# A change to a kernel

A Trainium2 kernel in raw Bass. Each change is traced through the code before it is run; then its result is given, and at the end why.

## The inputs

The reference program's inputs, by name, type and shape:

~~~text
L0_attn_x: float32 [2, 1024, 512]
L0_attn_Wq: float32 [512, 512]
L0_attn_bq: float32 [512]
L0_attn_Bq: float32 [16, 512]
L0_attn_Aq: float32 [512, 16]
L0_attn_Wk: float32 [512, 512]
L0_attn_bk: float32 [512]
L0_attn_Bk: float32 [16, 512]
L0_attn_Ak: float32 [512, 16]
L0_attn_Wv: float32 [512, 512]
L0_attn_bv: float32 [512]
L0_attn_Bv: float32 [16, 512]
L0_attn_Av: float32 [512, 16]
L0_attn_Wo: float32 [512, 512]
L0_attn_bo: float32 [512]
L0_attn_Bo: float32 [16, 512]
L0_attn_Ao: float32 [512, 16]
L0_ffn_Wg: float32 [512, 8]
L0_ffn_W1: float32 [8, 512, 704]
L0_ffn_W3: float32 [8, 512, 704]
L0_ffn_W2: float32 [8, 704, 512]
L0_ffn_sw1: float32 [512, 704]
L0_ffn_sw3: float32 [512, 704]
L0_ffn_sw2: float32 [704, 512]
~~~

## The kernel

This version passes the check below. Parts that the changes do not touch are left out, as marked.

~~~python
from contextlib import ExitStack
import concourse.bass as bass
from concourse import mybir
F32 = mybir.dt.float32
FR = mybir.dt.float32r
BF16 = mybir.dt.bfloat16
U32 = mybir.dt.uint32
ACT = mybir.ActivationFunctionType
ALU = mybir.AluOpType
AX = mybir.AxisListType
P = 128
B, L, D = 2, 1024, 512
T = B * L
NT = T // P
DC = D // P
HEADS = 16
HD = D // HEADS
HG = P // HD
NG = HEADS // HG
RANK = 16
LORA = 8.0 / RANK
SCALE = float(HD) ** -0.5
HALF = 512
KC = L // P
E = 8
CAP = T // E
F = 704
# ... lines 28 to 34 stand in the diff
    def __init__(self, nc, start, end):
        self.nc, self.at, self.end = nc, start, end
    def __call__(self, name, shape, dt):
        size = mybir.dt.size(dt)
        for n in shape[1:]:
            size *= n
        t = self.nc.alloc_sbuf_tensor_at(name, shape, dt, offset=self.at)
        self.at += (size + 31) // 32 * 32
        assert self.at <= self.end, (name, self.at, self.end)
        return t
class Chain:
    def __init__(self, eng, sem, base=0):
        self.eng, self.sem, self.base, self.k = eng, sem, base, 0
    def __call__(self, ins):
        ins.then_inc(self.sem, 1)
# ... lines 50 to 69 left out
LAST_EVEN = ("m vl mm mlm mm om e mm m pmi "
             "- pm mpmqm ipm v mp p pp mmm q "
             "vivv p - rpi pnhq p vv - pz qpp "
             "p v")
LAST_ODD = ("- - - - - vle - pi - - "
            "oq pp ipvi i - qp p - pp n "
            "vv - pq p - - php vvp z pq "
            "pp lvve")
HALVES = 4 * NG
ZERO_HALVES = (2, 6)
SUMS = [7] * (HALVES - 3) + [6, 7, 6]
def adds(n):
    return sum(2 * (k - 1) for k in SUMS[:n])
def lates(n):
    return sum(KC - k for k in SUMS[:n])
# ... lines 85 to 90 stand in the diff
PRO_PROJ = [(1, 0), (1, 1), (0, 0), (0, 1), (1, 0), (1, 1), (0, 0)]
def half_order(slot, last):
    if last and slot:
        text = (LAST_FIRST, LAST_EVEN, LAST_ODD)[slot - 1]
    else:
        text = ODD if slot % 2 else EVEN
    return [() if word == "-" else tuple(word) for word in text.split()]
def half_uses(slot, last):
    odd = slot % 2
    if last and slot:
        uses = smax_uses(1, EARLY[1]) + smax_uses(2, 0, LAST_EARLY) if slot == 1 else smax_uses(1, LAST_EARLY)
    else:
        uses = smax_uses(1, EARLY[odd]) + smax_uses(2, 0, EARLY[1 - odd])
    order = []
    for work in half_order(slot, last):
        for w in work:
            if w == "m":
                order.append(uses.pop(0))
            elif w == "r":
# ... lines 110 to 122 left out
        before = len(PRO_USES) if self.first else n_uses(h + 3, last and h > 0)
        self.before = before
# ... lines 125 to 154 left out
def emit(nc, ctx, x, W, bias, bo, Bm, Am, Wg, W1, W3, W2, sw1, sw3, sw2, out):
    sems = {}
    def sem(name):
        if name not in sems:
            sems[name] = ctx.enter_context(nc.semaphore(name))
        return sems[name]
    bank = [ctx.enter_context(nc.psum_tensor(f"bank{i}", [P, 512], F32))[:] for i in range(8)]
    work, score_bank = bank[0:WORK], bank[WORK:WORK + SCORE]
    pj, ov, dn = bank[5:8]
    wt_d = nc.dram_tensor("wt_d", [4, 2, P, DC, D], F32).ap()
    v_d = nc.dram_tensor("v_d", [T, D], F32).ap()
    attn_d = nc.dram_tensor("attn_d", [2, D, T], F32).ap()
    xd_d = nc.dram_tensor("xd_d", [E * CAP, D], F32).ap()
    gate_d = nc.dram_tensor("gate_d", [E * CAP, 1], F32).ap()
    oe_d = nc.dram_tensor("oe_d", [E * CAP, D], F32).ap()
# ... lines 170 to 175 left out
    ident = keep("ident", [P, P], F32)
    ones32 = keep("ones32", [P, HD], F32)
    zeros = keep("zeros", [P, D // 8], F32)
# ... lines 179 to 183 left out
    plane = [[att(f"plane_{m}{s}", [P, L], FR) for s in ("hi", "lo")] for m in "qk"]
    Wsl = att("Wsl", [P, 2, 2, DC, P], FR)
    V = [att(f"V{i}", [P, KC, P], F32) for i in range(2)]
    small_at = att.at
    bcol = att("bcol", [P, 2], F32)
# ... lines 189 to 195 left out
    Ks.append(att("Ks1", [P, HG, L], FR))
    prob = [att(f"prob{i}", [P, HG, HALF], F32) for i in range(RING)]
    sum_at = att.at - RING * HG * HALF * 4
    psum = att("psum", [P, HG, HALF], F32)
    stp = Arena(nc, overlay, att.at)
    w_raw = [stp(f"w_raw{i}", [P, DC, D], F32) for i in range(2)]
    xin = [stp(f"xin{i}", [P, D], F32) for i in range(4)]
    fresh = Arena(nc, small_at - V_BYTES * 2, small_at)
    xin += [fresh(f"xin{i}", [P, D], F32) for i in range(4, 8)]
    w_stage = [[stp(f"w_stage{i}{s}", [P, D], FR) for s in ("hi", "lo")] for i in range(2)]
    wv = [stp(f"wv{s}", [P, DC, D], FR) for s in ("hi", "lo")]
    bv_bc = stp("bv_bc", [P, D], F32)
    v_sb = [stp(f"v_sb{i}", [P, D], F32) for i in range(2)]
    bs = stp("bs", [P, 4, D], FR)
    as_ = stp("as_", [P, 4, D], FR)
# ... lines 211 to 217 stand in the diff
    freed = early.at
    at = [[early(f"at{i}{s}", [P, DC, P], FR) for s in ("hi", "lo")] for i in range(4)]
    wo = [early(f"wo{s}", [P, DC, D], FR) for s in ("hi", "lo")]
    xr = [early(f"xr{i}", [P, D], F32) for i in range(4)]
    early_end = early.at
    bo_bc = early("bo_bc", [P, D], F32)
    wg_raw = early("wg_raw", [P, DC, E], F32)
    st6 = early("st6", [P, NT, 6], F32)
    mv = early("mv", [P, NT, 2], F32)
    ln_v, ln_s, ln_r, ln_t, ln_scale, ln_shift = (early(f"ln_{n}", [P, NT], F32) for n in ("v", "s", "r", "t", "scale", "shift"))
    mid = Arena(nc, small_at - V_BYTES, overlay)
    raw2 = [mid(f"raw2_{i}", [P, D], F32) for i in range(2)]
    r3 = {n: mid(f"r3_{n}", [P, NT, E], F32) for n in ("lg", "d", "ex", "c", "oh", "s0", "s1", "io")}
    r2 = {n: mid(f"r2_{n}", [P, NT], F32) for n in ("mx", "sm", "gate", "em", "ps", "keep", "flat", "t")}
    tri = mid("tri", [P, P], BF16)
# ... lines 233 to 237 left out
    ln2_v, ln2_s, ln2_r, ln2_t, ln2_scale, ln2_shift = (mid(f"ln2_{n}", [P, NT], F32) for n in ("v", "s", "r", "t", "scale", "shift"))
    gate_sb = mid("gate_sb", [P, E * CAP // P], F32)
    wide = Arena(nc, overlay, sum_at)
    rows_b = wide("rows_b", [P, NT // 2, D], F32)
# ... lines 242 to 245 left out
    xdi = [late(f"xdi{i}", [P, D], F32) for i in range(2)]
    late_at = late.at
    w13 += [[late(f"w13_{c}{s}", [P, 2 if c < FC - 1 else 1, DC, P], FR) for s in ("hi", "lo")] for c in (4, 5)]
    gate = Arena(nc, late_at, late.at)
    wgp = [gate(f"wgp{s}", [P, DC, P], FR) for s in ("hi", "lo")]
    lgT = gate("lgT", [E, T], F32)
    ffn = Arena(nc, freed, early_end)
    w2 = [ffn(f"w2{s}", [P, FC, D], FR) for s in ("hi", "lo")]
    sa = [ffn(f"sa{i}", [P, 512], F32) for i in range(2)]
    hid = [[ffn(f"hid{i}{s}", [P, 512], FR) for s in ("hi", "lo")] for i in range(2)]
    oe_sb = [ffn(f"oe_sb{i}", [P, D], F32) for i in range(2)]
    last_hid = xdi[0][:].bitcast(FR)
    block = ctx.enter_context(nc.Block())
    def score_at(v, i):
        if v.n == HALVES - 1:
            return (score_bank + work)[i % (SCORE + WORK)]
        return score_bank[i % SCORE]
    def f32(ap):
# ... lines 264 to 269 stand in the diff
        k = (n - 1) * DC + dc
        return (k % 4, k // 4) if n < 3 else (k % 2, 2 + (k - 2 * DC) // 2)
    def x1_bank(t):
        return bank[(2, 3, 5)[t % 3]]
    def o_bank(t):
        return pj if t < NT // 2 else bank[(0, 1, 4)[t % 3]]
    def cols(i, j):
        return bass.ds(i * 512 + j * P, P)
    def slot_cols(k, j):
        return slice(k * CAP + j * P, k * CAP + (j + 1) * P)
    def up_cols(wd, c):
        return wd.rearrange("(c p) h -> p c h", p=P)[:, :, c * P:min((c + 1) * P, F)]
    @block.sync
    def _(sp):
# ... lines 284 to 290 stand in the diff
        def load_w(n):
# ... lines 292 to 299 stand in the diff
        def store_w(n):
            for dc in range(DC):
                i, _ = staged(n, dc)
# ... lines 303 to 326 stand in the diff
            dst, parts = ((Qs[b], (0, 1, 0)), (Ks[b], (0, 0, 1)))[m]
            for hh in (2 * pair, 2 * pair + 1):
                for r, s in enumerate(parts):
                    sp.dma_start(f32(dst[32 * r:32 * r + 32, hh, :]),
                                 f32(plane[m][s][32 * hh:32 * hh + 32, :])).then_inc(sem(f"{'qk'[m]}_stack_{pair}"), 16)
        def put_mrow(b, hf, need):
            sp.wait_ge(sem("wk_done"), need)
            for hh in range(HG):
                sp.dma_start(f32(Qs[b][96:97, hh, hf * HALF:(hf + 1) * HALF]),
                             f32(mrow[4 * hh:4 * hh + 4, :])).then_inc(sem("mrow_ld"), 16)
        def next_mrow(v):
            if ("mrow",) in v.uses:
                put_mrow((v.slot + 1) % 4 // 2, 1 - v.hf, value(v.number(v.find(("mrow",)) + 1)))
        def stack_unit(b, k_need, q_need, v=None):
            sp.wait_ge(sem("pj_done"), k_need)
            stack(b, 1, 0)
            sp.wait_ge(sem("pj_done"), q_need)
            stack(b, 0, 0)
            if v is not None:
# ... lines 346 to 355 stand in the diff
            sp.wait_ge(sem(f"v_st{i}"), 16 * NT // 4)
        sp.wait_ge(sem("x_t"), NT)
        load_v(0, 0)
        store_w(3)
        put_mrow(0, 0, PRO_USES.index(("mrow",)) + 1)
        def half(v):
            if v.proj and v.slot % 2 == 0:
                stack_unit(1 - v.b, value(v.projected()), value(v.projected(1)), v)
                c, used = value(v.g * P + (v.h // 4 * P + v.b * P)), value(v.halves(KC))
                if v.first:
                    for i in range(2):
                        sp.wait_ge(sem(f"v_st{i}"), 16 * NT // 2)
                else:
                    sp.wait_ge(sem("pv_done"), used)
                load_v(1 - v.b, c)
            elif v.proj and v.slot == 1:
                c, need = value((v.g + 1) * P), value(v.projected())
                sp.wait_ge(sem("pj_done"), need)
                load_slot(c)
# ... lines 375 to 394 left out
        def clear(i):
# ... lines 396 to 399 left out
            sp.dma_start(xd_d.rearrange("(p n) (a b) -> p (n a) b", p=P, a=8)[:, i * n * 8:(i + 1) * n * 8, :],
                         zeros[:].unsqueeze(1).to_broadcast([P, n * 8, D // 8])).then_inc(sem("xd_zero"), 16)
        def load_wo():
            for m in "qk":
                for pair in range(HG // 2):
                    sp.wait_ge(sem(f"{m}_stack_{pair}"), 2 * NG * 96)
            for i in range(2):
                sp.wait_ge(sem(f"w_st{i}"), 32 * 4)
            for s in range(2):
                sp.dma_start(f32(wo[s][:]), wt_d[3, s]).then_inc(sem("wo_ld"), 16)
# ... lines 410 to 412 left out
        def load_bo(v):
            sp.wait_ge(sem("pv_done"), v.halves(KC))
            sp.dma_start(bo_bc[:], bo.rearrange("(o d) -> o d", o=1).to_broadcast([P, D])).then_inc(sem("bo_ld"), 16)
# ... lines 416 to 428 left out
        def store(v):
# ... lines 430 to 432 left out
            for s, part in enumerate((f32(attn_hi[:]), attn_sb[hf][:])):
                sp.dma_start(attn_d[s][bass.ds(r, P), b * L + hf * HALF:b * L + (hf + 1) * HALF],
# ... lines 435 to 470 left out
        def load_slots(e):
            for j in range(2):
# ... lines 473 to 476 left out
                sp.dma_start(xdi[j][:], xd_d[bass.ds(r, P), :]).then_inc(sem(f"xd_ld{j}"), 16)
        def expert_weights(e):
            return [w[bass.ds(e, 1)].rearrange("o a b -> (o a) b") for w in (W1, W3, W2)]
# ... lines 480 to 497 left out
            if t < 14:
                sp.wait_ge(sem("out_rdy"), t + 1)
            else:
                sp.wait_ge(sem("out_rdy_v"), t - 13)
            sp.dma_start(out_rows[t * P:(t + 1) * P, :], rows(t)).then_inc(sem("out_st"), 16)
        sp.wait_ge(sem("out_st"), 16 * NT)
    @block.gpsimd
    def _(po):
        po.memset(ident[:], 0.0).then_inc(sem("blank"), 1)
        po.memset(ones32[:], 1.0).then_inc(sem("const"), 1)
        po.memset(zeros[:], 0.0).then_inc(sem("zeros"), 1)
        po.wait_ge(sem("blank"), 1)
        po.affine_select(out=ident[:], in_=ident[:], compare_op=ALU.not_equal, fill=1.0, base=0,
                         pattern=[[-1, P]], channel_multiplier=1).then_inc(sem("const"), 1)
# ... lines 512 to 522 stand in the diff
        t = V_FIRST
        for w in "".join(PRO_ORDER.split()):
            if w == "a":
                store_v(t)
                t += 1
        for i in range(2):
            po.wait_ge(sem(f"w_st{i}"), 32 * 4)
        po.memset(f32(Ks[1][96:97, :, :]), 1.0).then_inc(sem("ks_ones"), 1)
        po.wait_ge(sem("ks_ones"), 2)
        def sums(n):
            if n:
                po.wait_ge(sem("den_done"), n)
            for kc in range(1, SUMS[n]):
                for p in range(2):
                    pr = slice(2 * p, 2 * p + 2)
# ... lines 538 to 563 left out
        po.affine_select(out=tri[:], in_=tri[:], compare_op=ALU.is_ge, fill=0.0, base=0,
                         pattern=[[1, P]], channel_multiplier=-1).then_inc(sem("rt_const"), 1)
# ... lines 566 to 570 left out
        for t in range(NT):
            po.indirect_dma_start(out=xd_d, out_offset=bass.IndirectOffsetOnAxis(ap=sidx[:, t:t + 1], axis=0),
# ... lines 573 to 575 left out
        for t in range(NT):
            po.indirect_dma_start(out=gate_d, out_offset=bass.IndirectOffsetOnAxis(ap=sidx[:, t:t + 1], axis=0),
                                  in_=r2["gate"][:, t:t + 1], in_offset=None, bounds_check=E * CAP - 1,
                                  oob_is_err=False).then_inc(sem("gate_put"), 16)
        def store_oe(e):
            for i in range(2):
                po.wait_ge(sem("oe_rdy"), e * 2 + (i + 3))
                po.dma_start(oe_d[bass.ds(e * CAP + i * P, P), :], oe_sb[i][:]).then_inc(sem(f"oe_st{i}"), 16)
# ... lines 584 to 588 left out
        for t in range(NT):
            po.indirect_dma_start(out=rows(t), out_offset=None, in_=oe_d,
                                  in_offset=bass.IndirectOffsetOnAxis(ap=sidx[:, t:t + 1], axis=0),
                                  bounds_check=E * CAP - 1, oob_is_err=False,
                                  compute_op=ALU.add).then_inc(sem(f"all_added{t}"), 16)
    @block.tensor
    def _(pe):
        def split3(dst, lhs, rhs):
            for dc in range(DC):
                for k, (a, b) in enumerate(SPLIT):
                    mm = nc.tensor.matmul(dst, lhs(a, dc), rhs(b, dc), start=dc == 0 and k == 0,
                                          stop=dc == DC - 1 and k == 2)
            return mm
        def turn(dst, src):
            for c in range(DC):
                mm = nc.tensor.transpose(dst[:, c * P:(c + 1) * P], src[:, c * P:(c + 1) * P], ident[:])
# ... lines 605 to 615 stand in the diff
            pe.wait_ge(sem("b_lo"), n + 1)
            pe.wait_ge(sem(f"w_ld{n % 2}"), 16 * (n // 2 + 1))
            for dc in range(start, stop):
                k = n * DC + dc
                dst = w_bank(k)
                if k >= 2:
                    pe.wait_ge(sem("w_lo"), k - 1)
                for oc in range(DC):
                    nc.tensor.matmul(dst[:, oc * P:(oc + 1) * P], w_raw[n % 2][:, oc, dc * P:(dc + 1) * P],
                                     ident[:], start=oc == 0, stop=False, is_transpose=True)
                mm = nc.tensor.matmul(dst, bs[0:RSTACK, m, dc * P:(dc + 1) * P], as_[0:RSTACK, m, :],
                                      start=False, stop=True)
                mm.then_inc(sem("w_mm"), 1)
# ... lines 629 to 634 stand in the diff
        def make_v(t, quarters=range(DC)):
# ... lines 636 to 641 stand in the diff
                for k, (a, p) in enumerate(SPLIT):
                    mm = nc.tensor.matmul(bank[6 + t % 2], xT[a][:, dc, t * P:(t + 1) * P], wv[p][:, dc, :],
# ... lines 644 to 659 stand in the diff
                if n is not None:
                    pe.wait_ge(sem("pj_done"), n)
            cols = slice(b * L + ph * HALF, b * L + (ph + 1) * HALF)
            for dc in quarters:
                for k, (a, p) in enumerate(SPLIT):
                    mm = nc.tensor.matmul(pj, Wsl[:, m, a, dc, :], xT[p][:, dc, cols], start=dc == 0 and k == 0,
                                          stop=dc == DC - 1 and k == 2)
            if DC - 1 in quarters:
                mm.then_inc(sem("pj_full"), 1)
        def use(j, kind, slot, nm_need):
            dst = work[j % WORK]
            if kind[0] == "smax":
                _, ahead, hh, qt, part = kind
                b, hf = (slot + ahead) % 4 // 2, (slot + ahead) % 2
                q0 = hf * HALF + qt * P
                mm = nc.tensor.matmul(dst, Qs[b][0:96, hh, q0:q0 + P], Ks[b][0:96, hh, part * 512:part * 512 + 512],
                                      start=True, stop=True)
            else:
                pe.wait_ge(sem("nm_rdy"), nm_need)
                mm = nc.tensor.transpose(dst[0:16, 0:P], nm[:], ident[:])
            mm.then_inc(sem("wk_full"), 1)
        for n, (m, ph) in enumerate(PRO_PROJ[:4]):
# ... lines 682 to 684 left out
            turn_x(8 + 2 * n, 10 + 2 * n)
            if n:
                make_v(7 + n)
        pe.wait_ge(sem("x_lo"), NT)
        n, piece, part, dc = 0, 0, 0, 0
        for w in "".join(PRO_ORDER.split()):
# ... lines 691 to 699 left out
            elif w == "v":
                make_v(V_FIRST + part // DC, (part % DC,))
                part += 1
            elif w == "p":
# ... lines 704 to 706 left out
            elif w == "w":
                weights(3, dc, dc + 1)
                dc += 1
        pe.wait_ge(sem("ks_ones"), 1)
        pe.wait_ge(sem("w_lo"), 4 * DC)
        pe.wait_ge(sem("v_done"), NT)
        def score(v, i):
# ... lines 714 to 717 left out
            elif i >= SCORE:
                pe.wait_ge(sem("wk_done"), v.number(0))
            elif not v.first:
# ... lines 721 to 725 left out
        def values(v, kc):
# ... lines 727 to 732 left out
            for hh in range(HG):
                mm = nc.tensor.matmul(ov[hh * HD:(hh + 1) * HD, :], V[b][:, kc % KC, hh * HD:(hh + 1) * HD],
# ... lines 735 to 757 left out
        def project(t, quarters=range(DC)):
            if 0 in quarters:
# ... lines 760 to 763 left out
                elif t < NT // 2:
                    pe.wait_ge(sem("y_done"), t)
                elif t >= NT // 2 + 3:
# ... lines 767 to 775 left out
        def half(v):
            pe.wait_ge(sem("mrow_ld"), v.halves(64, 64))
            if v.n == 2:
                pe.wait_ge(sem("ks_ones"), 2)
            j, piece, kc = 0, 0, -1
            for i in range(HG * KC):
                score(v, i)
                for w in v.order[i]:
# ... lines 784 to 787 left out
                    elif w == "l" and not v.first:
                        late_sum(*late.pop(0))
                    elif w == "e" and not v.first:
                        early_sum(early.pop(0))
                    elif w == "p" and v.proj:
# ... lines 793 to 796 left out
                    elif w == "p" and v.last and v.slot >= 2:
                        project(4 * (v.slot - 2) + piece // DC, (piece % DC,))
                        piece += 1
                    elif w in "mr":
# ... lines 801 to 820 left out
        def logits(i):
# ... lines 822 to 824 left out
            elif i == 0:
                pe.wait_ge(sem("at_done"), 4 * NG + 1)
            split3(bank[6 + i % 2], lambda a, dc: wgp[a][:, dc, :],
                   lambda p, dc: xT[p][:, dc, i * 512:(i + 1) * 512]).then_inc(sem("lg_full"), 1)
        def up_half(c, half, width, rhs):
            return split3(bank[2 * (c % 2) + half][:, 0:width], lambda a, dc: w13[c][a][:, half, dc, :], rhs)
# ... lines 831 to 837 left out
        def down_tiles(c, tiles, last=False):
            products = SPLIT if c < FC - 1 else ((0, 0), (0, 1))
            for i in tiles:
                for k, (a, p) in enumerate(products):
                    lhs = last_hid if last else hid[c % 2][a][:]
                    mm = nc.tensor.matmul(bank[4 + i], lhs[:, i * P:(i + 1) * P], w2[p][:, c, :],
# ... lines 844 to 874 left out
        for t in range(NT):
            mm = nc.tensor.transpose(bank[6][:, t * E:(t + 1) * E], lgT[:, t * P:(t + 1) * P], ident[0:E, 0:E])
# ... lines 877 to 881 left out
        nc.tensor.matmul(bank[7][:, 0:P], tri[:], choices, start=True, stop=True)
        nc.tensor.matmul(bank[7][:, P:2 * P], allone[:], choices, start=True, stop=True).then_inc(sem("rt_mm"), 1)
# ... lines 884 to 898 left out
        turn_slots(0, bank[0:2])
# ... lines 900 to 906 left out
        def expert(e, k, first=False, last=False):
            q, sets = e * FC + 2 * FC, e * FC + FC
            for c in range(1, FC):
# ... lines 910 to 914 left out
                if c == 3 and not last:
                    pe.wait_ge(sem("xd_lo"), e * 2 + 2)
                    turn_slots(e + 1, bank[6:8])
# ... lines 918 to 943 left out
                down(c - 1, q3, again, 512)
        down(FC - 3, q3, again, 512)
        pe.wait_ge(sem("conv2"), again + FC)
        pe.wait_ge(sem("hid_lo"), q3 + (FC + 1))
        down_tiles(FC - 2, (0, 1))
        pe.wait_ge(sem("hid_lo"), q3 + (FC + 2))
        for i in (0, 1):
            down_tiles(FC - 1, (i,), last=True).then_inc(sem("last_full"), 1)
        for i in (2, 3):
            down_tiles(FC - 2, (i,))
            down_tiles(FC - 1, (i,), last=True).then_inc(sem("last_full"), 1)
    @block.scalar
    def _(ac):
        ACTV = nc.scalar.activation
        ac.sem_inc(sem("oe_rdy"), 2)
# ... lines 959 to 969 stand in the diff
            for dc in range(start, stop):
                i, before = staged(n, dc)
                ac.wait_ge(sem("w_mm"), n * DC + dc + 1)
                if n and before:
                    ac.wait_ge(sem(f"w_st{i}"), 32 * before)
                ACTV(w_stage[i][0][:] if n else wv[0][:, dc, :], w_bank(n * DC + dc),
                     ACT.Identity).then_inc(sem("w_hi"), 1)
        def turned_x(start, stop):
            for t in range(start, stop):
# ... lines 979 to 994 stand in the diff
            if stack_need is not None:
                for pair in range(HG // 2):
                    ac.wait_ge(sem(f"{'qk'[m]}_stack_{pair}"), stack_need)
            ACTV(plane[m][0][:, ph * HALF:(ph + 1) * HALF], pj, ACT.Identity,
                 bias=bcol[:, m:m + 1]).then_inc(sem("pl_hi"), 1)
        for n, (m, ph) in enumerate(PRO_PROJ[:4]):
            plane_hi(m, ph, n + 1, 48, None)
            turned_x(8 + 2 * n, 10 + 2 * n)
        i, dc = 4, 0
        for w in "".join(PRO_ORDER.split()):
            if w == "q":
                plane_hi(*PRO_PROJ[i], i + 1, 48, 96)
                i += 1
            elif w == "s":
                weights(3, dc, dc + 1)
                dc += 1
        for i in range(2):
            ac.wait_ge(sem(f"w_st{i}"), 32 * 4)
            ac.wait_ge(sem(f"v_st{i}"), 16 * NT // 2)
        def half(v):
            done = 0
            for kc in range(KC):
# ... lines 1017 to 1023 left out
                for hh in range(HG):
                    i = HG * kc + hh
                    ac.wait_ge(sem("st_full"), v.halves(HG * KC, i + 1))
                    ACTV(prob[kc % RING][:, hh, :], score_at(v, i), ACT.Exp, scale=SCALE).then_inc(sem("exp_done"), 1)
                    for w in v.order[i]:
                        if w == "o" and not v.first:
                            take_ov(v)
                        elif w == "h" and not v.first:
                            split_hi(v)
                        elif w == "q" and v.proj:
# ... lines 1034 to 1037 left out
        def take_ov(v):
# ... lines 1039 to 1041 left out
            ACTV(attn_sb[hf][:], ov, ACT.Copy).then_inc(sem("ov_read"), 1)
        def split_hi(v):
# ... lines 1044 to 1046 left out
            ACTV(attn_hi[:], dn, ACT.Identity).then_inc(sem("attn_hi"), 1)
        def root(k, start, stop):
            ac.wait_ge(sem("ln_var"), k)
            ACTV(ln_s[:, start:stop], ln_v[:, start:stop], ACT.Sqrt).then_inc(sem("ln_root"), 1)
        def x1(k, start, stop):
            ac.wait_ge(sem("ln_shift"), k)
            for t in range(start, stop):
                ACTV(rows(t), rows(t), ACT.Identity, scale=ln_scale[:, t:t + 1],
                     bias=ln_shift[:, t:t + 1]).then_inc(sem("x1_rdy"), 1)
# ... lines 1056 to 1062 left out
        def wgp_split():
            ac.wait_ge(sem("wgp_zero"), 2)
            ac.wait_ge(sem("wg_ld"), 16)
            ACTV(wgp[0][:, :, 0:E], wg_raw[:], ACT.Identity).then_inc(sem("wgp_hi"), 1)
# ... lines 1067 to 1069 left out
        def take_logits(i):
            ac.wait_ge(sem("lg_full"), i + 1)
            ACTV(lgT[:, i * 512:(i + 1) * 512], bank[6 + i % 2][0:E, :], ACT.Copy).then_inc(sem("lg_ev"), 1)
        def conv(kind, c, sets, need):
            if kind == 13:
# ... lines 1075 to 1077 left out
                ACTV(w13[c][0][:], raw13[c % 2][:, 0:1 + (c < FC - 1)], ACT.Identity).then_inc(sem("conv13_hi"), 1)
            else:
# ... lines 1080 to 1082 left out
                ACTV(w2[0][:, c], raw2[c % 2][:], ACT.Identity).then_inc(sem("conv2_hi"), 1)
        def step(c, q, width, last=False):
# ... lines 1085 to 1087 left out
            ACTV(sa[r][p0:P, 0:width], bank[2 * r][0:P - p0, 0:width], ACT.Silu).then_inc(sem("sa_rdy"), 1)
# ... lines 1089 to 1091 left out
            ACTV((last_hid if last else hid[r][0][:])[p0:P, 0:width], sa[r][p0:P, 0:width], ACT.Identity).then_inc(sem("hid_hi"), 1)
# ... lines 1093 to 1103 left out
        def slots_hi(e, k, banks):
            for j in range(2):
                ac.wait_ge(sem("xd_t"), e * 2 + (j + 1))
                ACTV(xT[0][:, :, slot_cols(k, j)], banks[j].rearrange("p (c n) -> p c n", c=DC),
# ... lines 1108 to 1128 left out
        ACTV(r3["ex"][:], r3["d"][:], ACT.Exp).then_inc(sem("rt_ex"), 1)
# ... lines 1130 to 1135 left out
        def take_oe(after):
            ac.wait_ge(sem("used2"), after * FC + (2 * FC + 2))
            for i in range(2):
                if not (isinstance(after, int) and after == 1):
                    ac.wait_ge(sem(f"oe_st{i}"), after * 16 - 16)
                ACTV(oe_sb[i][:], bank[4 + i], ACT.Copy,
                     scale=gate_sb[:, bass.ds(after * 2 - 2 + i, 1)]).then_inc(sem("oe_rdy"), 1)
        def expert(e, k, first=False, last=False):
            steps(e * FC + 2 * FC, CAP, (e + 1, e * FC + FC), (e + 2, e * FC + 2 * FC), between=None if first else e,
                  slots=None if last else (e + 1, 1 - k, bank[6:8]))
        steps(FC, 512, None, (1, FC), turned_after=FC - 1, slots=(0, 0, bank[0:2]))
# ... lines 1147 to 1155 left out
        def normalised(start, stop):
            for t in range(start, stop):
                ACTV(rows(t), rows(t), ACT.Identity, scale=ln2_scale[:, t:t + 1],
                     bias=ln2_shift[:, t:t + 1]).then_inc(sem("out_rdy"), 1)
        def root2(k, start, stop):
            ac.wait_ge(sem("ln_var"), k)
            ACTV(ln2_s[:, start:stop], ln2_v[:, start:stop], ACT.Sqrt).then_inc(sem("ln_root"), 1)
# ... lines 1163 to 1166 left out
                ac.wait_ge(sem("ln_shift"), 4)
                normalised(0, 4)
        normalised(4, 12)
        root2(5, 12, NT)
        ac.wait_ge(sem("ln_shift"), 5)
        normalised(12, 14)
    @block.vector
    def _(ve):
        TT, TS, RED = nc.vector.tensor_tensor, nc.vector.tensor_scalar, nc.vector.tensor_reduce
        ve.sem_inc(sem("at_done"), 1)
        ve.sem_inc(sem("h_done"), 2)
        ve.sem_inc(sem("hid_lo"), 2)
        for i in range(2):
            ve.sem_inc(sem(f"at_st{i}"), 32)
        def turned(i, j, src, hi, lo):
# ... lines 1182 to 1192 stand in the diff
        def weights(n, start=0, stop=DC):
            for dc in range(start, stop):
                i, before = staged(n, dc)
                hi, lo = (w_stage[i][s][:] if n else wv[s][:, dc, :] for s in range(2))
                ve.wait_ge(sem("w_hi"), n * DC + dc + 1)
                if n and before:
                    ve.wait_ge(sem(f"w_st{i}"), 32 * before)
                TT(lo, w_bank(n * DC + dc), f32(hi), ALU.subtract).then_inc(sem("w_lo"), 1)
        def turned_x(start, stop):
            for t in range(start, stop):
                turned(t // 4, t % 4, bank[t % 4], "x_hi", "x_lo")
        def make_v(t):
            ve.wait_ge(sem("v_mm"), t + 1)
# ... lines 1206 to 1225 stand in the diff
            nc.vector.scalar_tensor_tensor(out=plane[m][1][:, part], in0=pj, scalar=bcol[:, m:m + 1],
                                           in1=f32(plane[m][0][:, part]), op0=ALU.add,
                                           op1=ALU.subtract).then_inc(sem("pj_done"), 1)
        def use(kind, j, n, hf, stack_need):
            src = work[j % WORK]
            ve.wait_ge(sem("wk_full"), n)
            if kind[0] == "smax":
                _, ahead, hh, qt, part = kind
                ins = RED(mx[(hf + ahead) % 2][:, 4 * hh + qt, part:part + 1], src, AX.X, ALU.max)
            else:
                if stack_need is not None:
                    ve.wait_ge(sem("mrow_ld"), stack_need)
                ins = nc.vector.tensor_copy(mrow[:], src[0:16, 0:P])
            ins.then_inc(sem("wk_done"), 1)
            if kind == LAST_SMAX:
                ve.wait_ge(sem("wk_done"), n)
                RED(nm[:], mx[1 - hf][:], AX.X, ALU.max, negate=True).then_inc(sem("nm_rdy"), 1)
        for n, (m, ph) in enumerate(PRO_PROJ[:4]):
            plane_lo(m, ph, n + 1)
            turned_x(8 + 2 * n, 10 + 2 * n)
            if n:
                make_v(7 + n)
        n, i, t, dc = 0, 4, V_FIRST, 0
        for w in "".join(PRO_ORDER.split()):
# ... lines 1250 to 1252 left out
            elif w == "a":
                make_v(t)
                t += 1
            elif w == "q":
                plane_lo(*PRO_PROJ[i], i + 1)
                i += 1
            elif w == "s":
                weights(3, dc, dc + 1)
                dc += 1
        def half(v):
            j, done, quarter = 0, 0, 0
            for i in range(HG * KC):
                for w in v.order[i]:
# ... lines 1266 to 1268 left out
                    elif w == "q" and v.proj:
# ... lines 1270 to 1272 left out
                    elif w == "i" and not v.first:
                        invert(v, quarter, quarter + 1)
                        quarter += 1
                    elif w == "n" and not v.first:
                        norm_out(v)
                    elif w == "z" and not v.first:
                        split_lo(v)
                    elif w == "q" and v.last and v.slot >= 2:
# ... lines 1281 to 1288 left out
        def norm_out(v):
# ... lines 1290 to 1292 left out
            TT(dn, attn_sb[hf][:], dn, ALU.mult).then_inc(sem("norm_done"), 1)
        def split_lo(v):
            ve.wait_ge(sem("attn_hi"), v.n)
            TT(attn_sb[1 - v.hf][:].bitcast(FR), dn, f32(attn_hi[:]), ALU.subtract).then_inc(sem("at_done"), 1)
# ... lines 1297 to 1314 left out
        def scales(k, start, stop):
            r, tt, v, scale = (x[:, start:stop] for x in (ln_r, ln_t, ln_v, ln_scale))
            ve.wait_ge(sem("ln_root"), k)
            link(nc.vector.reciprocal(r, ln_s[:, start:stop]))
            link(TT(tt, r, r, ALU.mult))
            link(TT(tt, tt, v, ALU.mult))
            link(TS(tt, tt, -0.5, 1.5, ALU.mult, ALU.add))
            link(TT(scale, r, tt, ALU.mult))
            nc.vector.scalar_tensor_tensor(out=ln_shift[:, start:stop], in0=mv[:, start:stop, 0], scalar=-1.0, in1=scale,
                                           op0=ALU.mult, op1=ALU.mult).then_inc(sem("ln_shift"), 1)
# ... lines 1325 to 1334 left out
        def conv(kind, c, sets):
            if kind == 13:
                ve.wait_ge(sem("conv13_hi"), sets * FC + (c + 1))
                TT(w13[c][1][:], raw13[c % 2][:, 0:1 + (c < FC - 1)], f32(w13[c][0][:]), ALU.subtract).then_inc(sem("conv13"), 1)
            else:
                ve.wait_ge(sem("conv2_hi"), sets * FC + (c + 1))
                p0 = tail(c)
                TT(w2[1][p0:P, c], raw2[c % 2][p0:P, :], f32(w2[0][p0:P, c]), ALU.subtract).then_inc(sem("conv2"), 1)
        def step(c, q, width, last=False):
            r, p0 = c % 2, tail(c)
            gated = bank[2 * r + 1] if c < FC - 1 else bank[2 * r]
            ve.wait_ge(sem("sa_rdy"), q + (c + 1))
            TT(sa[r][p0:P, 0:width], gated[p0:P, 0:width], sa[r][p0:P, 0:width], ALU.mult).then_inc(sem("h_done"), 1)
# ... lines 1348 to 1350 left out
            TT(rest, sa[r][p0:P, 0:width], f32(high[p0:P, 0:width]),
               ALU.subtract).then_inc(sem("hid_lo"), 1)
# ... lines 1353 to 1357 left out
        TT(wgp[1][:, :, 0:E], wg_raw[:], f32(wgp[0][:, :, 0:E]), ALU.subtract).then_inc(sem("wgp_lo"), 1)
# ... lines 1359 to 1374 left out
        def over_e(t):
            return t[:].unsqueeze(2).to_broadcast([P, NT, E])
# ... lines 1377 to 1380 left out
        nc.vector.tensor_copy(r3["lg"][:], by_t(bank[6])).then_inc(sem("lg_read"), 1)
        ve.wait_ge(sem("lg_read"), 1)
        link(RED(r2["mx"][:], r3["lg"][:], AX.X, ALU.max))
        TT(r3["d"][:], r3["lg"][:], over_e(r2["mx"]), ALU.subtract).then_inc(sem("rt_d"), 1)
        ve.wait_ge(sem("rt_d"), 1)
        ve.wait_ge(sem("iota"), 1)
        link(nc.vector.scalar_tensor_tensor(out=r3["c"][:], in0=r3["d"][:], scalar=0.0, in1=r3["io"][:],
                                            op0=ALU.is_equal, op1=ALU.mult))
# ... lines 1389 to 1396 left out
        link(nc.vector.tensor_copy(r3["s0"][:, 1:NT, :], by_t(bank[7], 1)[:, 0:NT - 1, :]))
# ... lines 1398 to 1402 left out
        TT(r3["c"][:], by_t(bank[7]), r3[a][:], ALU.add).then_inc(sem("pos_rdy"), 1)
        ve.wait_ge(sem("pos_rdy"), 1)
        link(TT(r3["c"][:], r3["c"][:], r3["oh"][:], ALU.mult))
        link(RED(r2["ps"][:], r3["c"][:], AX.X, ALU.add))
        link(TS(r2["keep"][:], r2["ps"][:], float(CAP), None, ALU.is_le))
        link(nc.vector.scalar_tensor_tensor(out=r2["flat"][:], in0=r2["em"][:], scalar=float(CAP), in1=r2["ps"][:],
                                            op0=ALU.mult, op1=ALU.add))
        link(TS(r2["t"][:], r2["keep"][:], -2.0 * E * CAP, 3.0 * E * CAP - 1.0, ALU.mult, ALU.add))
        link(TT(r2["t"][:], r2["t"][:], r2["flat"][:], ALU.add))
        nc.vector.tensor_copy(sidx[:], r2["t"][:]).then_inc(sem("routed"), 1)
        def slots_lo(e, k, banks):
            for j in range(2):
                ve.wait_ge(sem("xd_hi"), e * 2 + (j + 1))
                part = slot_cols(k, j)
                TT(xT[1][:, :, part], banks[j].rearrange("p (c n) -> p c n", c=DC), f32(xT[0][:, :, part]),
                   ALU.subtract).then_inc(sem("xd_lo"), 1)
# ... lines 1419 to 1427 left out
        def add_shared(i, q):
            ve.wait_ge(sem("used2"), q + (FC + 2))
            ve.wait_ge(sem(f"scat{i}"), 16 * 4)
            for j in range(4):
# ... lines 1432 to 1434 left out
                TT(rows(t), bank[4 + j], rows(t), ALU.add).then_inc(sem("acc_done"), 1)
# ... lines 1436 to 1441 left out
        steps(FC, 512, None, 1, slots=(0, 0, bank[0:2]), turned_after=FC - 1)
        add_shared(1, FC)
        def expert(e, k, last=False):
            steps(e * FC + 2 * FC, CAP, e + 1, e + 2, slots=None if last else (e + 1, 1 - k, bank[6:8]))
# ... lines 1446 to 1464 left out
        def scales2(k, start, stop):
            r, tt, v, scale = (x[:, start:stop] for x in (ln2_r, ln2_t, ln2_v, ln2_scale))
            ve.wait_ge(sem("ln_root"), k)
            link(nc.vector.reciprocal(r, ln2_s[:, start:stop]))
            link(TT(tt, r, r, ALU.mult))
            link(TT(tt, tt, v, ALU.mult))
            link(TS(tt, tt, -0.5, 1.5, ALU.mult, ALU.add))
            link(TT(scale, r, tt, ALU.mult))
            nc.vector.scalar_tensor_tensor(out=ln2_shift[:, start:stop], in0=mv2[:, start:stop, 0], scalar=-1.0, in1=scale,
                                           op0=ALU.mult, op1=ALU.mult).then_inc(sem("ln_shift"), 1)
# ... lines 1475 to 1482 left out
        for t in range(12, NT):
# ... lines 1484 to 1486 left out
            TT(rows(t), bank[t - 8], rows(t), ALU.add).then_inc(sem("acc_done"), 1)
# ... lines 1488 to 1491 left out
        for t in (14, 15):
            TS(rows(t), rows(t), ln2_scale[:, t:t + 1], ln2_shift[:, t:t + 1], ALU.mult,
# ... lines 1494 to 1496 left out
_OUTS = [((B, L, D), "float32")]
def build(nc, args):
# ... lines 1499 to 1501 left out
    with ExitStack() as ctx:
        emit(nc, ctx, by_name["L0_attn_x"], per["W"], per["b"][:3], per["b"][3], per["B"], per["A"], *ff, by_name["out"])
# ... lines 1504 to 1520 left out
~~~

## The check

Each version is built for the chip and then run in the instruction-level simulator with its race detector on. The run must end, and the outputs must be finite and agree with the reference within bounds. A version can fail by a data race, a semaphore race, a deadlock, NaN or inf, wrong values, a read of memory that it has not written, or a refusal by the build. The simulator fills memory that was never written with NaN and refuses most reads of bytes that still belong to an earlier tile. The race detector takes semaphore waits and drains, with what follows from them, as order. Queue order serves between TensorE's matmuls and transposes, except in the row-tile case below; on another engine it does not order a compute instruction's write after an earlier compute instruction's read, whatever the distance. It also counts as data races, when nothing orders them, two engines on one PSUM bank and 32-partition quadrant, reads included; two matmuls from different row tiles of one tiling mode into one bank and quadrant; and two Pool instructions in which different Q7 cores both read or both write the same 16 partitions, the cores being counted from each operand's start partition. A wait on an engine's compute instruction covers its earlier compute instructions. Most reads of SBUF or PSUM bytes last written under another tensor's name are refused, padding included.

## Change 1, to the kernel above

~~~diff
--- before.py
+++ after.py
@@ -28,7 +28,7 @@
 FC = 6
 FTAIL = F - 5 * P
 EPS = 1e-5
-W_ORDER = (2, 0, 1, 3)
+W_ORDER = (2, 1, 0, 3)
 RSTACK = 80
 SPLIT = ((0, 0), (0, 1), (1, 0))
 class Arena:
@@ -85,6 +85,7 @@
 LAST_SMAX = smax_uses(1)[-1]
 PRO_USES = smax_uses(1) + smax_uses(2, 0, 4) + [("mrow",)] + smax_uses(2, 4, EARLY[0])
 V_FIRST = 11
+FIRST_ORDER = "AAAAB xx WWWW B V x WW V x WW B V x WW V x WW V x B V x V V".replace(" ", "")
 PROJECTED = 7 + 4 * (2 * NG - 2)
 PRO_ORDER = ("vvvv a vm vm vm vm a wm pm pmm pm pm s vm vmm q vm vm a wm vm s vmm vm "
              "vm a pm pmm pm pm wm mm s q vm vm vmm vm a wm m s r pmm pmm pmm pmm q")
@@ -211,7 +212,8 @@
     spare = Arena(nc, small_at - V_BYTES * 2 - 2 * DC * DC * P * 2 - 4 * L * 4, small_at)
     w_stage += [[spare(f"w_stage{i}{s}", [P, D], FR) for s in ("hi", "lo")] for i in (2, 3)]
     raw = Arena(nc, region, small_at)
-    lora_a = raw("lora_a", [P, DC, 4, 2 * RANK], F32)
+    lora_c = raw("lora_c", [P, 4, DC, RANK], F32)
+    lora_a = raw("lora_a", [P, 4, DC, 3, 2 * RANK], F32)
     lora_b = raw("lora_b", [P, 4, D], F32)
     early = Arena(nc, region, small_at - V_BYTES)
     rows_a = early("rows_a", [P, NT // 2, D], F32)
@@ -264,6 +266,8 @@
         return ap.bitcast(F32)
     def rows(t):
         return (rows_a if t < NT // 2 else rows_b)[:, t % (NT // 2)]
+    def a_bank(n):
+        return bank[(7, 6, 3, 2)[n]]
     def w_bank(k):
         return bank[(4 if k < 3 * DC else WORK) + k % 2]
     def staged(n, dc):
@@ -284,7 +288,7 @@
         def value(e):
             return e if isinstance(e, int) else sp.snap(e)
         for m in range(4):
-            sp.dma_start(lora_a[:, :, m, 0:RANK], Am[m].rearrange("(c p) r -> p c r", p=P)).then_inc(sem("lora_ld"), 16)
+            sp.dma_start(lora_c[:, m], Am[m].rearrange("(p c) r -> p c r", c=DC)).then_inc(sem("lora_ld"), 16)
         def load_b(m):
             for r in range(0, RSTACK, RANK):
                 sp.dma_start(lora_b[r:r + RANK, m], Bm[m]).then_inc(sem("b_ld_first" if m == W_ORDER[0] else "b_ld"), 16)
@@ -292,8 +296,8 @@
             if n >= 2:
                 sp.wait_ge(sem("w_mm"), DC * (n - 1))
             sp.dma_start(w_raw[n % 2][:], W[W_ORDER[n]].rearrange("(c p) d -> p c d", p=P)).then_inc(sem(f"w_ld{n % 2}"), 16)
-        def load_x(i):
-            for t in range(4 * i, 4 * i + 4):
+        def load_x(start, stop):
+            for t in range(start, stop):
                 if t >= 8:
                     sp.wait_ge(sem("x_t"), t - 7)
                 sp.dma_start(xin[t % 8][:], x_rows[t * P:(t + 1) * P, :]).then_inc(sem(f"x_ld{t % 8}"), 16)
@@ -303,24 +307,27 @@
                 sp.wait_ge(sem("w_lo"), n * DC + dc + 1)
                 for s in range(2):
                     sp.dma_start(wt_d[W_ORDER[n], s][:, dc, :], f32(w_stage[i][s][:])).then_inc(sem(f"w_st{i}"), 16)
+        load_b(W_ORDER[0])
+        load_x(0, 1)
         load_w(0)
-        load_b(W_ORDER[0])
-        load_x(0)
+        load_x(1, 2)
         load_w(1)
         for m in W_ORDER[1:]:
             load_b(m)
-        load_x(1)
+        load_x(2, 4)
+        sp.dma_start(bv_bc[:], bias[2].rearrange("(o d) -> o d", o=1).to_broadcast([P, D])).then_inc(sem("bv_ld"), 16)
+        load_x(4, 6)
         load_w(2)
-        sp.dma_start(bv_bc[:], bias[2].rearrange("(o d) -> o d", o=1).to_broadcast([P, D])).then_inc(sem("bv_ld"), 16)
-        load_x(2)
+        load_x(6, 8)
         store_w(1)
-        store_w(2)
+        def load_part(m, c):
+            for s in range(2):
+                sp.dma_start(f32(Wsl[:, m, s]), wt_d[m, s][:, :, bass.ds(c, P)]).then_inc(sem("qk"[m] + "_ld"), 16)
+            sp.dma_start(bcol[:, m:m + 1],
+                         bias[m][bass.ds(c, P)].rearrange("(p o) -> p o", o=1)).then_inc(sem("qk"[m] + "_ld"), 16)
         def load_slot(c):
             for m in (1, 0):
-                for s in range(2):
-                    sp.dma_start(f32(Wsl[:, m, s]), wt_d[m, s][:, :, bass.ds(c, P)]).then_inc(sem("qk"[m] + "_ld"), 16)
-                sp.dma_start(bcol[:, m:m + 1],
-                             bias[m][bass.ds(c, P)].rearrange("(p o) -> p o", o=1)).then_inc(sem("qk"[m] + "_ld"), 16)
+                load_part(m, c)
         def load_v(b, c):
             sp.dma_start(V[b][:], v_rows[:, b * KC:(b + 1) * KC, bass.ds(c, P)]).then_inc(sem(f"v_ld{b}"), 16)
         def stack(b, m, pair):
@@ -346,10 +353,16 @@
                 next_mrow(v)
             stack(b, 1, 1)
             stack(b, 0, 1)
+        load_x(8, 10)
+        for i in range(4):
+            sp.wait_ge(sem(f"w_st{i}"), 32)
+        load_part(1, 0)
+        store_w(2)
+        load_x(10, 12)
         for i in range(4):
             sp.wait_ge(sem(f"w_st{i}"), 32 * 2)
-        load_slot(0)
-        load_x(3)
+        load_part(0, 0)
+        load_x(12, 16)
         load_w(3)
         stack_unit(0, 2, 4)
         for i in range(2):
@@ -512,11 +525,7 @@
         def store_v(t):
             po.wait_ge(sem("v_done"), t + 1)
             po.dma_start(v_d[t * P:(t + 1) * P, :], v_sb[t % 2][:]).then_inc(sem(f"v_st{t % 2}"), 16)
-        po.wait_ge(sem("const"), 2)
-        po.memset(lora_a[:, :, :, RANK:2 * RANK], 0.0).then_inc(sem("as_zero"), 1)
-        po.wait_ge(sem("as_zero"), 1)
-        po.memset(f32(as_[0:RSTACK]), 0.0).then_inc(sem("as_zero"), 1)
-        po.wait_ge(sem("as_zero"), 2)
+        po.memset(lora_a[:], 0.0).then_inc(sem("as_zero"), 1)
         po.memset(f32(Ks[0][96:97, :, :]), 1.0).then_inc(sem("ks_ones"), 1)
         for t in range(V_FIRST):
             store_v(t)
@@ -605,11 +614,12 @@
             return mm
         pe.sem_inc(sem("used2"), 2)
         pe.wait_ge(sem("const"), 2)
-        pe.wait_ge(sem("lora_ld"), 16 * 4)
-        pe.wait_ge(sem("as_zero"), 1)
-        for oc in range(DC):
-            mm = nc.tensor.transpose(bank[7][:, oc * P:(oc + 1) * P], lora_a[:, oc].rearrange("p m r -> p (m r)"), ident[:])
-        mm.then_inc(sem("a_t"), 1)
+        pe.wait_ge(sem("a_wide"), 1)
+        for n in range(4):
+            for c in range(DC):
+                mm = nc.tensor.transpose(a_bank(n)[0:RSTACK, c * P:(c + 1) * P],
+                                         lora_a[:, W_ORDER[n], c].rearrange("p g r -> p (g r)")[:, 0:RSTACK], ident[:])
+            mm.then_inc(sem("a_t"), 1)
         def weights(n, start=0, stop=DC):
             m = W_ORDER[n]
             pe.wait_ge(sem("a_lo"), n + 1)
@@ -629,6 +639,8 @@
         def turn_x(start, stop):
             for t in range(start, stop):
                 pe.wait_ge(sem(f"x_ld{t % 8}"), t // 8 * 16 + 16)
+                if t in (2, 3):
+                    pe.wait_ge(sem("a_lo"), 4)
                 if t >= 4:
                     pe.wait_ge(sem("x_lo"), t - 3)
                 turn(bank[t % 4], xin[t % 8]).then_inc(sem("x_t"), 1)
@@ -636,6 +648,8 @@
             if 0 in quarters:
                 pe.wait_ge(sem("w_lo"), DC)
                 pe.wait_ge(sem("x_lo"), t + 1)
+                if t == 0:
+                    pe.wait_ge(sem("a_lo"), 2)
                 if t >= 2:
                     pe.wait_ge(sem("v_done"), t - 1)
             for dc in quarters:
@@ -644,16 +658,17 @@
                                           start=dc == 0 and k == 0, stop=dc == DC - 1 and k == 2)
             if DC - 1 in quarters:
                 mm.then_inc(sem("v_mm"), 1)
-        weights(0)
-        turn_x(0, 4)
-        weights(1)
-        pe.wait_ge(sem("a_lo"), 4)
-        for t in range(2):
-            make_v(t)
-        turn_x(4, 8)
-        weights(2)
-        for t in range(2, 8):
-            make_v(t)
+        x, k, t = 0, 0, 0
+        for w in FIRST_ORDER:
+            if w == "x":
+                turn_x(x, x + 1)
+                x += 1
+            elif w == "W":
+                weights(k // DC, k % DC, k % DC + 1)
+                k += 1
+            elif w == "V":
+                make_v(t)
+                t += 1
         def project_unit(m, ph, b, quarters, n, ld_need):
             if 0 in quarters:
                 pe.wait_ge(sem("qk"[m] + "_ld"), ld_need)
@@ -959,11 +974,12 @@
         def turned(i, j, src, full, done):
             ac.wait_ge(sem(full[0]), i * 4 + (j + 1 + full[1]))
             ACTV(xT[0][:, :, cols(i, j)], src.rearrange("p (c n) -> p c n", c=DC), ACT.Identity).then_inc(sem(done), 1)
-        def factors(n):
+        def a_factor(n):
+            ac.wait_ge(sem("a_t"), n + 1)
+            ACTV(as_[0:RSTACK, W_ORDER[n]].rearrange("p (n c) -> p n c", c=DC),
+                 a_bank(n)[0:RSTACK, :].rearrange("p (c n) -> p n c", c=DC), ACT.Copy, scale=LORA).then_inc(sem("a_ev"), 1)
+        def b_factor(n):
             m = W_ORDER[n]
-            ac.wait_ge(sem("a_t"), 1)
-            for r in (0, 32):
-                ACTV(as_[r:r + RANK, m], bank[7][32 * m:32 * m + RANK, :], ACT.Copy, scale=LORA).then_inc(sem("a_ev"), 1)
             ac.wait_ge(sem("b_ld" if n else "b_ld_first"), 16 * (RSTACK // RANK) * (3 if n else 1))
             ACTV(bs[0:RSTACK, m], lora_b[0:RSTACK, m], ACT.Identity).then_inc(sem("b_hi"), 1)
         def weights(n, start=0, stop=DC):
@@ -979,16 +995,20 @@
                 turned(t // 4, t % 4, bank[t % 4], ("x_t", 0), "x_hi")
         ac.wait_ge(sem("zeros"), 1)
         ACTV(nm[:, 0:1], zeros[:, 0:1], ACT.Copy)
-        ac.wait_ge(sem("as_zero"), 2)
-        factors(0)
-        weights(0)
-        factors(1)
-        turned_x(0, 4)
-        weights(1)
-        factors(2)
-        factors(3)
-        turned_x(4, 8)
-        weights(2)
+        x, k, na, nb = 0, 0, 0, 0
+        for w in FIRST_ORDER:
+            if w == "A":
+                a_factor(na)
+                na += 1
+            elif w == "B":
+                b_factor(nb)
+                nb += 1
+            elif w == "x":
+                turned_x(x, x + 1)
+                x += 1
+            elif w == "W":
+                weights(k // DC, k % DC, k % DC + 1)
+                k += 1
         def plane_hi(m, ph, n, slot_need, stack_need):
             ac.wait_ge(sem("pj_full"), n)
             ac.wait_ge(sem("qk"[m] + "_ld"), slot_need)
@@ -1182,11 +1202,20 @@
             ve.wait_ge(sem(hi), i * 4 + (j + 1))
             TT(xT[1][:, :, cols(i, j)], src.rearrange("p (c n) -> p c n", c=DC), f32(xT[0][:, :, cols(i, j)]),
                ALU.subtract).then_inc(sem(lo), 1)
-        def factors(n):
+        ve.wait_ge(sem("as_zero"), 1)
+        ve.wait_ge(sem("lora_ld"), 16 * 4)
+        nc.vector.tensor_copy(lora_a[:, :, :, :, 0:RANK].rearrange("p m c g r -> p (m c) g r"),
+                              lora_c[:].rearrange("p m c r -> p (m c) r").unsqueeze(2).to_broadcast([P, 4 * DC, 3, RANK])
+                              ).then_inc(sem("a_wide"), 1)
+        def a_factor(n):
             m = W_ORDER[n]
-            ve.wait_ge(sem("a_ev"), 2 * n + 2)
-            nc.vector.scalar_tensor_tensor(out=as_[64:64 + RANK, m], in0=bank[7][32 * m:32 * m + RANK, :], scalar=LORA,
-                                           in1=f32(as_[0:RANK, m]), op0=ALU.mult, op1=ALU.subtract).then_inc(sem("a_lo"), 1)
+            ve.wait_ge(sem("a_ev"), n + 1)
+            low = as_[64:64 + RANK, m].rearrange("p (n c) -> p n c", c=DC)
+            nc.vector.scalar_tensor_tensor(out=low, in0=a_bank(n)[64:64 + RANK, :].rearrange("p (c n) -> p n c", c=DC),
+                                           scalar=LORA, in1=f32(low), op0=ALU.mult,
+                                           op1=ALU.subtract).then_inc(sem("a_lo"), 1)
+        def b_factor(n):
+            m = W_ORDER[n]
             ve.wait_ge(sem("b_hi"), n + 1)
             TT(bs[32:32 + RANK, m], lora_b[32:32 + RANK, m], f32(bs[32:32 + RANK, m]),
                ALU.subtract).then_inc(sem("b_lo"), 1)
@@ -1206,20 +1235,25 @@
             if t >= 2:
                 ve.wait_ge(sem(f"v_st{t % 2}"), 16 * (t // 2))
             TT(v_sb[t % 2][:], bank[6 + t % 2], bv_bc[:], ALU.add).then_inc(sem("v_done"), 1)
-        factors(0)
-        weights(0)
-        factors(1)
-        turned_x(0, 4)
-        weights(1)
-        factors(2)
-        factors(3)
-        ve.wait_ge(sem("bv_ld"), 16)
-        for t in range(2):
-            make_v(t)
-        turned_x(4, 8)
-        weights(2)
-        for t in range(2, 8):
-            make_v(t)
+        x, k, t, na, nb = 0, 0, 0, 0, 0
+        for w in FIRST_ORDER:
+            if w == "A":
+                a_factor(na)
+                na += 1
+            elif w == "B":
+                b_factor(nb)
+                nb += 1
+            elif w == "x":
+                turned_x(x, x + 1)
+                x += 1
+            elif w == "W":
+                weights(k // DC, k % DC, k % DC + 1)
+                k += 1
+            elif w == "V":
+                if t == 0:
+                    ve.wait_ge(sem("bv_ld"), 16)
+                make_v(t)
+                t += 1
         def plane_lo(m, ph, n):
             part = slice(ph * HALF, (ph + 1) * HALF)
             ve.wait_ge(sem("pl_hi"), n)
~~~

### Trace

1. Hunks in order.
- `W_ORDER` becomes (2, 1, 0, 3): n=1 is K (m=1), n=2 is Q (m=0).
- `FIRST_ORDER` drives the prologue on PE, ScalarE and VectorE.
- `raw` gets `lora_c` [P,4,4,16] and `lora_a` [P,4,4,3,32].
- `a_bank(n)`: banks 7, 6, 3, 2.
- Sync: A lands in `lora_c` in "(p c)" layout; `load_x` takes ranges; loads reordered; `store_w(2)` moves later; `load_part` is split out with `w_st` waits.
- Pool: one memset of all `lora_a` (`as_zero` 1); the `as_` memset and its waits go.
- PE: 16 transposes behind `a_wide`; new `a_lo` waits; loop over `FIRST_ORDER`.
- ScalarE, VectorE: `a_factor`, `b_factor`; a VectorE broadcast copy raising `a_wide`.

2. Letter counts. x: 2+6 = 8, W: 4+2·4 = 12, V: 8, A: 4, B: 1+1+1+1 = 4. Later code starts at tile 8 and `weights(3)`, so the counts fit. Sequence: A0-3 B0 x0 x1 W0-3 B1 V0 x2 W4 W5 V1 x3 W6 W7 B2 V2 x4 W8 W9 V3 x5 W10 W11 V4 x6 B3 V5 x7 V6 V7. `b_lo` n+1 precedes each first use: B1 before W4, B2 before W8. Each V t follows x t.

3. Space. `raw` is 1024 + 6144 + 8192 = 15360 bytes, up from 10240. It starts at `region`, and what it aliases is declared in left-out lines. Does the larger overlay collide with a write such as `xT`? In PE order x0 follows the A transposes; ScalarE's x0 follows B0 only, while `lora_b` is read by B1 to B3 after x0 and x1 are written. The old code also ran `factors(2)` after `turned_x(0, 4)`, but the offsets moved: `lora_b` was at 2048..10240 and is now 7168..15360. If `xT` (32 KiB per half, [P, DC, T]) starts at `region`, bytes 0..8192 are dc=0, tile t at 512t; bytes 8192..16384 are dc=1, tile t at 8192+512t. `lora_b` m sits at 7168+2048m: m=1 at 9216..11264 would be dc=1 tiles 2..5, and B1 precedes x2 on ScalarE, while m=0 at 7168..9216 would cover tiles 0 and 1 before B2. Under that same assumption the passing code would break (`lora_b` m=1 at 4096, m=3 at 8192..10240 hit by tiles 0..3 before `factors(3)`), so `xT` does not start there. The allocation lines 179 to 183 and 189 to 195 are left out; the printed `spare` offset puts planes, `Wsl`, `V` at the end of the region, and the alias stays undecided.

4. `lora_a` chain. Pool memset → `as_zero` 1 → VectorE also waits `lora_ld` 64 → copy → `a_wide` → PE. The copy's patterns are 4-D, `(m c)` merges since the m step 384 = 4·96 elements. Input columns 0:80 of (g r) hold A at 0:16, 32:48, 64:80, zeros at 16:32 and 48:64. So the PSUM rows 0:80 carry zeros where the removed memset put them, and ScalarE's copy writes all of `as_[0:80, m]`: no unwritten row reaches the matmul.

5. Layout. `lora_c[p, m, c]` holds row 4p+c; the transpose of chunk c puts it at column c·128+p; `"p (c n) -> p n c"` read and `"p (n c) -> p n c"` write place it at 4n+c. Correct order. VectorE's low part: `LORA·psum − f32(low)` on rows 64:80, in place elementwise, after `a_ev` n+1. Pairing stays hi·hi (0:16), b_lo·a_hi (32:48), b_hi·a_lo (64:80). One SBUF input, one PSUM input, both starting at partition 64: legal. ScalarE and VectorE on one bank are ordered by `a_ev`.

6. Bank reuse. x0, x1 use banks 0, 1. x2, x3 use banks 2, 3 (`a_bank(3)`, `a_bank(2)`), closed by `pe.wait_ge(sem("a_lo"), 4)`. V0 writes bank 6, closed by `a_lo` 2; V1 writes bank 7, read by A0, covered by the same wait. W uses banks 4, 5 with `w_lo` k−1. The `a_lo` wait covers ScalarE's reads through `a_ev`.

7. Deadlock between Sync and compute. Sync: `load_w(2)` waits `w_mm` 4; W0-3 need `w_ld0`, `b_ld_first`, x0, x1, all issued earlier. `load_x(6, 8)` follows without wait. `store_w(1)` waits `w_lo` 5..8; W4-7 need x2, x3, `bv_ld`, `b_ld`, `w_ld1`, all issued. `load_x(8, 10)` waits `x_t` 1, 2. `store_w(2)` waits `w_lo` 9..12, needing x4, x5, `w_ld0` 32, and `w_st{i}` 32 from `store_w(1)`: `staged(2, dc)` gives k=4..7, slot k%4, before 1. All available. `load_x(10, 12)` needs `x_t` 4; `load_x(12, 16)` `x_t` 8, with x6, x7 loaded. V needs Pool's `store_v`, which waits only `v_done`. No cycle.

8. `w_st` values. `sp.wait_ge(w_st{i}, 32)` comes before `store_w(2)`, so exactly two DMAs per slot have been issued. `load_part(1, 0)` reads `wt_d[1]`, written by `store_w(1)` since `W_ORDER[1]` = 1. `load_part(0, 0)` follows waits of 64 and reads `wt_d[0]`. ScalarE's wait for 32 is unambiguous: `store_w(2)` on slot i waits for that `w_lo`, after ScalarE's wait. `k_ld`, `q_ld` each reach 48.

9. Does `load_part(1, 0)` now run before its target is free? Before, `Wsl` was written after all staging finished; now `Wsl[:, 1]` is written while W8..W11 still use `w_stage[2]`, `w_stage[3]` in `spare`. Offsets back from `small_at`: `V` 2·4096 = 8192 (`V_BYTES` 4096 if per buffer), `Wsl` 2·2·4·128·4 = 8192 bytes, planes 4·4096 = 16384. `spare` starts at small_at − 8192 − 2·4·4·128·2 (=8192) − 16384, which is the start of the planes; check: 2·16·128·2 = 8192, equal to `Wsl`. The four stage tiles take 4·2048 = 8192 bytes, within planes q hi and q lo. `Wsl` is clear. `fresh` (`xin` 4..7, 8192 bytes) overlays `V`, unchanged. `bcol` starts at `small_at`, outside `raw`.

10. Planes against staging. `PRO_PROJ` writes K planes first (offset 8192 onward, free), then Q planes behind `q_ld` 48, which follows `w_st` 64. Of the loads, ScalarE's K plane write needs only `k_ld`; it does not touch the stage bytes. `pj` is bank 5: the first projection must follow VectorE's read of W11 (bank 5). V4's wait `x_lo` 5 is too early, but x6 waits `x_lo` 3, V5 waits `v_done` 4 and `x_lo` 6, V6 waits `x_lo` 7; VectorE runs x6 after W11, so `x_lo` 7 covers it. `k_ld` no longer gives that order; V6's wait does.

11. Removed waits. Pool lost `const` 2 and the `as_zero` waits. The memsets that follow write `lora_a` and `Ks[0]` row 96; whether these alias each other is in left-out lines. The Pool rule on different Q7 cores concerns operands on the same partitions: the `Ks[0][96:97]` memset, counted from its start partition, is core 0 writing partition 96, while the preceding `lora_a` memset writes partitions 96..111 through core 6. The removed line `po.wait_ge(sem("as_zero"), 2)` stood directly before it and ordered exactly this pair in the passing code. Now `po.memset(lora_a[:], 0.0)` and `po.memset(f32(Ks[0][96:97, :, :]), 1.0)` stand back to back with no wait; the only earlier Pool wait, `blank` 1, covers only the `ident` memset, so the `ones32`, `zeros` and `affine_select` writes are unordered against it too. The check counts two Pool instructions in which different cores write the same 16 partitions, when nothing orders them, as a race, and the Trainium skill, "GPSIMD Engine Reference", states that consecutive Pool instructions are no barrier between cores. The full-width memsets use matching cores and do not clash among themselves.

12. Weighing. Layout, banks, semaphore counts and DRAM order all close. The open fault is step 11: the partition-96 memset lost its ordering wait, present on every schedule and at the very start. The alias of step 3 is unseen and ranks below. A data race on Pool is the expected first failure.

Verdict before the run: it fails with a data race (chance of passing: 14 in 100).

### Result

The version failed with a data race.

~~~text
RaceCondition: Serialization hazard (Pool instruction with Q7 core 6 writing SBUF partitions 96-111 then Pool instruction with Q7 core 0 writing SBUF partitions 96-111): the earlier instruction is Pool instruction #10 and engine Pool is only synchronized with Pool instructions through #5 when the current instruction issues; two Q7 cores both reading, or both writing, the same 16 SBUF partitions at the same time can corrupt data and hang the Pool engine (seen on trn2 hardware). Make the Pool engine wait for the earlier instruction's completion before it issues the current one.
Earlier instruction:
I-1061 :  PL Memset out=[dt.float32@lora_a_104_set:[[1536, 128], [1, 1536]]] mode=Const constant=0  update:S[as_zero]++1
Current instruction:
I-1062 :  PL Memset out=[dt.float32@Ks0_55_set+393216:[[4096, 1], [1, 4096]]] mode=Const constant=1065353216  update:S[ks_ones]++1
~~~

## Trying a fix

Step 11 found it: instruction #10 is the `lora_a` memset with core 6 on partitions 96-111, and I-1062 is the `Ks[0][96:97]` memset with core 0. Pool is synchronized only through #5. A wait on `as_zero` at 1 between them must replace the deleted one.

~~~diff
--- before.py
+++ after.py
@@ -527,4 +527,5 @@
             po.dma_start(v_d[t * P:(t + 1) * P, :], v_sb[t % 2][:]).then_inc(sem(f"v_st{t % 2}"), 16)
         po.memset(lora_a[:], 0.0).then_inc(sem("as_zero"), 1)
+        po.wait_ge(sem("as_zero"), 1)
         po.memset(f32(Ks[0][96:97, :, :]), 1.0).then_inc(sem("ks_ones"), 1)
         for t in range(V_FIRST):
~~~

The wait covers the `lora_a` memset and every earlier Pool instruction, so core 0 writes partition 96 only after core 6 has finished. `as_zero` is raised once, by that memset, which waits on no other engine, so no cycle arises. The `Ks[1]` memset comes later and uses core 0 too. The remaining risk is a fault hidden so far, above all the placement of the larger `raw` arena, whose neighbours stand in left-out lines; it likely fits. Chance of passing: 82 in 100.

The patched version passed the check.

The run confirms that the wait on `as_zero` at 1 clears the reported race and that no other failure shows in the check; the patched version was not run on a chip. The patch cures the fault and gives up only the chance for Pool to start the `Ks[0]` memset before the `lora_a` memset has completed. The forecast's placement of the larger `raw` arena rested on left-out lines.

## Why change 1 failed

By the check's rule, two Pool instructions race, when nothing orders them, if different Q7 cores both write the same 16 partitions, the cores being counted from each operand's start partition; that the two tensors differ does not matter. The Trainium skill, "GPSIMD Engine Reference", states that consecutive Pool instructions are no barrier between cores.

In the passing kernel `po.wait_ge(sem("as_zero"), 1)` already ordered the `lora_a` memset before the later Pool writes. The message says such a pair was seen on trn2 hardware; this version on a chip was not run.

The trace in hindsight. The verdict before the run was right, and step 11 decided it. One detail there needs correction. It says of the removed wait on `as_zero` at 2 that it "ordered exactly this pair". The wait at 1, which stood before the `as_` memset, had already ordered the `lora_a` memset ahead; the wait at 2 added the `as_` memset, which covers partitions 0 to 79.

Step 9's phrase "after all staging finished" holds for W4 to W11 only: the old code called `load_slot(0)` before `load_w(3)`, so `weights(3)` was staged later.

In step 3's parenthesis on the old code, only m=3 would be hit by tiles 0 to 3 under its assumption; m=1 at 4096 to 6144 would lie on tiles 8 to 11, which does not change its conclusion.

Step 3 rested on left-out allocation lines, step 9 on a guessed `V_BYTES` of 4096, and step 11's alias remark on unseen lines. The patched version adds only the one wait and passes, so those alias doubts are settled for the check, not for the chip.

To carry over. When waits between Pool instructions are removed, list each operand's partitions and count the cores from its start partition. Where different cores both read or both write the same 16 partitions, a wait that covers the earlier instruction, or an explicit drain, must stand between the two, even when the tensors differ. A write starting at partition 96 after a full-width write is such a pair.
